# A change to a kernel

A Trainium2 kernel in raw Bass. Each change is traced through the code before it is run; then its result is given, and at the end why.

## The inputs

From the reference program:

~~~python
kernel_name = 'mk_metaformer_d4_conv_nchw256_r4_b543c5'
~~~

The reference program's inputs, by name, type and shape:

~~~text
x: float32 [8, 64, 32, 32]
L0_conv_bn_gamma: float32 [64]
L0_conv_bn_beta: float32 [64]
L0_conv_wk: float32 [64, 64]
L0_conv_bk: float32 [64]
L0_conv_wq: float32 [64, 64]
L0_conv_bq: float32 [64]
L0_conv_wv: float32 [64, 64]
L0_conv_bv: float32 [64]
L0_conv_w_fc1: float32 [2, 2]
L0_conv_b_fc1: float32 [2]
L0_conv_w_fc2: float32 [2, 2]
L0_conv_b_fc2: float32 [2]
L0_conv_w_se: float32 [2]
L0_conv_b_se: float32 []
L0_conv_w_rep: float32 [64, 64]
L0_conv_b_rep: float32 [64]
L0_ffn_gate_w: float32 [64, 16]
L0_ffn_gate_b: float32 [16]
L0_ffn_w1: float32 [16, 64, 128]
L0_ffn_w2: float32 [16, 64, 128]
L0_ffn_w3: float32 [16, 128, 64]
L1_conv_w1: float32 [16, 64]
L1_conv_w2: float32 [64, 16]
L1_conv_w_exp: float32 [8, 16]
L1_conv_weight: float32 [8, 64, 64, 3, 3]
L1_ffn_Wg: float32 [64, 8]
L1_ffn_bg: float32 [8]
L1_ffn_W1: float32 [8, 64, 256]
L1_ffn_b1: float32 [8, 256]
L1_ffn_W2: float32 [8, 256, 64]
L1_ffn_b2: float32 [8, 64]
L2_conv_conv_w: float32 [16, 64]
L2_conv_conv_b: float32 [16]
L2_conv_conv_k_w: float32 []
L2_conv_conv_k_b: float32 []
L2_conv_conv_k2_w: float32 []
L2_conv_conv_k2_b: float32 []
L2_conv_conv_kernel_w: float32 [25]
L2_conv_conv_kernel_b: float32 [25]
L2_conv_conv_kernel2_w: float32 [9]
L2_conv_conv_kernel2_b: float32 [9]
L2_conv_fuse_w: float32 [32, 16]
L2_conv_fuse_b: float32 [32]
L2_conv_adap_b: float32 [16]
L2_conv_atrous_b: float32 [16]
L2_ffn_Wg: float32 [64, 8]
L2_ffn_bg: float32 [8]
L2_ffn_W1: float32 [8, 64, 256]
L2_ffn_b1: float32 [8, 256]
L2_ffn_W2: float32 [8, 256, 64]
L2_ffn_b2: float32 [8, 64]
L3_conv_offset_w: float32 [18, 64, 3, 3]
L3_conv_offset_b: float32 [18]
L3_conv_deform_w: float32 [64, 64, 3, 3]
L3_conv_gn_gamma: float32 [64]
L3_conv_gn_beta: float32 [64]
L3_ffn_gate_w: float32 [64, 16]
L3_ffn_gate_b: float32 [16]
L3_ffn_w1: float32 [16, 64, 128]
L3_ffn_w2: float32 [16, 64, 128]
L3_ffn_w3: float32 [16, 128, 64]
~~~

## The kernel

This version passes the check below. Parts that the changes do not touch are left out, as marked.

~~~python
from contextlib import ExitStack
import numpy as np
import concourse.bass as bass
from concourse import mybir
ALU = mybir.AluOpType
ACT = mybir.ActivationFunctionType
F32 = mybir.dt.float32
F32R = mybir.dt.float32r
AX = mybir.AxisListType
P = 128
B, C, H, W = 8, 64, 32, 32
HALVES = 2
IMAGES = B // HALVES
PIX = H * W
N = IMAGES * PIX
TILES = N // P
BANK = 512
HEADS = 2
HK = C // HEADS
# ... lines 20 to 22 left out
        self.experts, self.hidden = experts, hidden
SWIGLU = Mixture(experts=16, hidden=128)
GELU = Mixture(experts=8, hidden=256)
CHUNK = BANK
CHUNKS = N // CHUNK
# ... lines 28 to 30 left out
def spread(ap, axis, count):
# ... lines 32 to 34 left out
def layer_norm(k, turn, eps, loads, router=None, stats=None):
    nc, x, xn = k.nc, k.x, k.xn
    WIDE = LN_TILES * P
    STEPS = N // WIDE
    ROWS = LN_TILES * HALVES
    t = turn * STEPS
    s, g = k.ln, k.gt
    with ExitStack() as ctx:
        def sb(name, shape):
            return ctx.enter_context(nc.sbuf_tensor(f"ln{turn}_{name}", shape, F32))
        def ps(name, shape):
            return ctx.enter_context(nc.psum_tensor(f"ln{turn}_{name}", shape, F32))
# ... lines 47 to 52 left out
        if router:
            top_two, w, tokens = router
# ... lines 55 to 57 left out
        def _(sp):
# ... lines 59 to 61 left out
            for to, source, semaphore in loads:
                sp.dma_start(to, source).then_inc(semaphore, 16)
# ... lines 64 to 71 left out
        def _(pe):
# ... lines 73 to 89 left out
            def scales(i):
                pe.wait_ge(s.scale, t + i + 1)
                if i >= 2:
                    pe.wait_ge(s.normed, t + i - 1)
                for q in range(LN_TILES):
                    last = pe.matmul(wide[:, i % 2, q * P:(q + 1) * P], k.rows[:, q * P:(q + 1) * P],
                                     scale[:, i % 2, :], start=True, stop=True)
                last.then_inc(s.wide, 1)
            def route(i):
                if i == 0:
                    pe.wait_ge(w.loaded, w.all)
                pe.wait_ge(s.normed, t + i + 1)
                for q in range(i * LN_TILES, (i + 1) * LN_TILES):
                    last = pe.matmul(raw[:, q, :], xn[:, q * P:(q + 1) * P], w.router[:], start=True, stop=True)
                last.then_inc(g.logits, 1)
            if turn == 0:
# ... lines 106 to 112 stand in the diff
                act.wait_ge(s.mean, t + i + 1)
                act.copy(xn[:, cols(i)], mean[:, i % 2, :]).then_inc(s.centred, 1)
                if i >= 2:
                    act.wait_ge(s.var, t + i - 1)
                act.activation(square[:, i % 2, :], mean[:, i % 2, :], ACT.Square).then_inc(s.squared, 1)
            def deviations(i):
                act.wait_ge(s.var, t + i + 1)
                if i >= 2:
                    act.wait_ge(s.scale, t + i - 1)
                act.activation(dev[:, i % 2, :], var[:, i % 2, 0:P], ACT.Sqrt,
                               bias=k.eps[eps][0:ROWS]).then_inc(s.dev, 1)
            def highs(i):
                act.wait_ge(s.normed, t + i + 1)
                act.copy(tokens[0][:, cols(i)], xn[:, cols(i)]).then_inc(g.high, 1)
            staggered(squares, deviations, *([highs] if router else []))
        if router:
            @block.gpsimd
            def _(pool):
                size = w.first.shape[1]
                pieces = [slice(i * size // STEPS, (i + 1) * size // STEPS) for i in range(STEPS)]
                pool.wait_ge(w.loaded, w.all)
                for i in range(STEPS):
                    pool.tensor_copy(w.high[:, pieces[i]], w.first[:, pieces[i]]).then_inc(g.w_high, 1)
# ... lines 136 to 143 left out
        def _(dve):
# ... lines 145 to 160 left out
            elif stats:
                def statistics(i):
                    dve.wait_ge(s.normed, t + i + 1)
                    ins = dve.bn_stats(stats[:, i, :], xn[:, cols(i)])
                    if i == STEPS - 1:
                        ins.then_inc(k.bn.stats, 1)
# ... lines 167 to 170 left out
class TopTwo:
    STEPS = 17
    def __init__(self, k, ctx, m):
        def sb(name, shape):
            return ctx.enter_context(k.nc.sbuf_tensor(f"gt{k.mixtures}_{name}", shape, F32))
        self.k, self.experts = k, m.experts
# ... lines 177 to 182 left out
    def done(self, dve, ins):
        self.step += 1
        ins.then_inc(self.k.gt.step, 1)
        dve.wait_ge(self.k.gt.step, self.step)
    def pick(self, dve, i):
        k, E, T = self.k, self.experts, self.tiles
# ... lines 189 to 191 left out
        self.done(dve, dve.tensor_tensor(equal[:], logits[:], spread(best[:], 2, E), ALU.is_equal))
        self.done(dve, dve.tensor_tensor(rank[:], equal[:], spread(k.countdown[:, 0:E], 1, T), ALU.mult))
        self.done(dve, dve.tensor_reduce(place[:], rank[:], AX.X, ALU.max))
        self.done(dve, dve.tensor_tensor(hot[:], rank[:], spread(place[:], 2, E), ALU.is_equal))
# ... lines 196 to 203 left out
    def gates(self, dve):
        k, E, T, small = self.k, self.experts, self.tiles, self.small
        dve.wait_ge(k.gt.exp, k.mixtures + 1)
        self.done(dve, dve.tensor_scalar(small[:, 2, :], small[:, 1, :], 1.0, None, ALU.add))
        self.done(dve, dve.reciprocal(small[:, 3, :], small[:, 2, :]))
        self.done(dve, dve.tensor_tensor(small[:, 2, :], small[:, 1, :], small[:, 3, :], ALU.mult))
        self.done(dve, dve.tensor_tensor(self.equal[:], self.one_hot[0][:], spread(small[:, 3, :], 2, E), ALU.mult))
        self.done(dve, dve.tensor_tensor(self.rank[:], self.one_hot[1][:], spread(small[:, 2, :], 2, E), ALU.mult))
        self.done(dve, dve.tensor_tensor(k.gate[:, 0:T * E].rearrange("p (t e) -> p t e", e=E), self.equal[:],
                                         self.rank[:], ALU.add))
        assert self.step == (k.mixtures + 1) * self.STEPS
def half(h):
# ... lines 216 to 221 stand in the diff
        self.k, self.E, self.s = k, E, k.mx
# ... lines 223 to 229 stand in the diff
                                self.own[:, i * CHUNK_TILES + q, :], self.k.identity[:])
        last.then_inc(self.s.turned.semaphore, 1)
    def keep(self, act, i, turned):
        self.s.turned.wait(act, i + 1)
# ... lines 234 to 259 stand in the diff
                self.store(sp, i - 1)
        if last_layer:
            self.store(sp, CHUNKS - 1)
            sp.wait_ge(k.stored, 16 * HALVES * CHUNKS)
    def store(self, sp, i):
        k = self.k
        self.s.added.wait(sp, self.E * (i + 1))
        j, at = i * CHUNK // PIX, i * CHUNK % PIX
        for h in range(HALVES):
            sp.dma_start(k.out[h * IMAGES + j, :, at:at + CHUNK], k.x[half(h), chunk(i)]).then_inc(k.stored, 16)
# ... lines 270 to 283 stand in the diff
    nc, x, s = k.nc, k.x, k.mx
    E = SWIGLU.experts
    SECOND, HIDDEN, OUT, GATED = 2, 2, 2, 3
    STEPS = CHUNKS * E
    name = f"mx{k.mixtures}_"
    weights = (w.high, w.low)
    def sb(n, shape):
        return ctx.enter_context(nc.sbuf_tensor(name + n, shape, F32))
    def ps(n, shape):
        return ctx.enter_context(nc.psum_tensor(name + n, shape, F32))
    hidden, gated = sb("hidden", [P, HIDDEN, HALVES, CHUNK]), sb("gated", [P, GATED, CHUNK])
    first, second = ps("first", [P, HALVES, CHUNK]), ps("second", [P, SECOND, HALVES, CHUNK])
    out = ps("out", [P, OUT, CHUNK])
    gates = Gates(k, ctx, E, name)
    block = ctx.enter_context(nc.Block())
    TURN_AT = 2
    def slot(n):
        i, e = n // E, n % E
        turns = min(CHUNKS - 1, i + (1 if e > TURN_AT else 0))
        return (n + turns + 1) % OUT
    def turn_slot(i):
        return 0 if i == 0 else (slot((i - 1) * E + TURN_AT) + 1) % OUT
    @block.tensor
    def _(pe):
        def first_layer(n):
# ... lines 309 to 321 stand in the diff
            s.hidden.wait(pe, n + 1)
            if n == 0:
                s.rows.wait(pe, 1)
            if n >= 2:
                s.gated.wait(pe, n - 1 if e != TURN_AT + 1 or i + 1 >= CHUNKS else n)
            if e == TURN_AT + 2 and i + 1 < CHUNKS:
                s.rows.wait(pe, i + 2)
            for h in range(HALVES):
                last = pe.matmul(out[half(h), slot(n), :], w.second[:, e * C:(e + 1) * C],
                                 hidden[:, n % HIDDEN, h, :], start=True, stop=True)
            last.then_inc(s.third.semaphore, 1)
        pe.wait_ge(k.gt.step, (k.mixtures + 1) * TopTwo.STEPS)
        gates.turn(pe, 0, out[:, turn_slot(0), :])
        for n in range(STEPS):
            first_layer(n)
            second_layer(n)
            if n >= 1:
                third_layer(n - 1)
                if (n - 1) % E == TURN_AT and (n - 1) // E + 1 < CHUNKS:
                    s.gated.wait(pe, n - 1)
                    gates.turn(pe, (n - 1) // E + 1, out[:, turn_slot((n - 1) // E + 1), :])
        third_layer(STEPS - 1)
    @block.scalar
    def _(act):
        top_two.exponential(act)
        gates.keep(act, 0, out[:, turn_slot(0), :])
        for n in range(STEPS):
            s.first.wait(act, n + 1)
            if n >= HIDDEN:
                s.third.wait(act, n - HIDDEN + 1)
            act.activation(hidden[:, n % HIDDEN], first[:], ACT.Silu).then_inc(s.act.semaphore, 1)
            if n % E == TURN_AT + 1 and n // E + 1 < CHUNKS:
                gates.keep(act, n // E + 1, out[:, turn_slot(n // E + 1), :])
    @block.vector
    def _(dve):
        def multiply(n):
            s.act.wait(dve, n + 1)
            s.second.wait(dve, n + 1)
            own = hidden[:, n % HIDDEN]
            dve.tensor_tensor(own, second[:, n % SECOND], own, ALU.mult).then_inc(s.hidden.semaphore, 1)
        def gate(n):
            s.third.wait(dve, n + 1)
            gates.wait(dve, n)
            if n >= GATED:
                s.added.wait(dve, n - GATED + 1)
            dve.tensor_tensor(gated[:, n % GATED, :], out[:, slot(n), :], gates.spread[:, n % gates.SLOTS, :],
                              ALU.mult).then_inc(s.gated.semaphore, 1)
        for i in range(2):
            top_two.pick(dve, i)
        top_two.gates(dve)
        for n in range(STEPS):
            multiply(n)
            if n >= 1:
                gate(n - 1)
# ... lines 376 to 382 stand in the diff
            place = x[:, chunk(n // E)]
            pool.tensor_tensor(place, place, gated[:, n % GATED, :], ALU.add).then_inc(s.added.semaphore, 1)
    @block.sync
    def _(sp):
        gates.serve(sp, last_layer)
    gates.count()
    for signal, count in ((s.first, STEPS), (s.act, STEPS), (s.second, STEPS), (s.hidden, STEPS), (s.third, STEPS)):
        signal.base += count
def mixture_gelu(k, ctx, w, tokens, top_two, last_layer):
# ... lines 392 to 398 stand in the diff
    def sb(n, shape):
        return ctx.enter_context(nc.sbuf_tensor(name + n, shape, F32))
# ... lines 401 to 467 stand in the diff
            e = n % E
            s.third.wait(dve, n + 1)
# ... lines 470 to 476 stand in the diff
            top_two.pick(dve, i)
        top_two.gates(dve)
        for n in range(STEPS):
# ... lines 480 to 486 stand in the diff
            place = x[:, chunk(n // E)]
            pool.tensor_tensor(place, place, gated[:, n % GATED, :], ALU.add).then_inc(s.added.semaphore, 1)
    @block.sync
    def _(sp):
        gates.serve(sp, last_layer)
    gates.count()
    for signal, count in ((s.first, STEPS * F), (s.act, STEPS * F), (s.third, STEPS)):
        signal.base += count
def conv0(k, layer, turn):
    nc, x, xn, s = k.nc, k.x, k.xn, k.c0
    QUADS = HALVES * HEADS
    GROUP = 4
    GROUPS = TILES // GROUP
    with ExitStack() as ctx:
        def sb(name, shape):
            return ctx.enter_context(nc.sbuf_tensor("c0_" + name, shape, F32))
        wk, wqv, cols = sb("wk", [P, P]), sb("wqv", [P, 2 * P]), sb("cols", [P, 5])
        bqv, wrep, fc = sb("bqv", [P, 2 * P]), sb("wrep", [HK, HEADS * C]), sb("fc", [1, 14])
        halves, quads, heads = sb("halves", [P, P]), sb("quads", [P, QUADS]), sb("heads", [P, P])
        gamma, beta, bk, b_rep, b_se = (cols[:, i:i + 1] for i in range(5))
        loads = layer_loads(k, [(wk, "c0_wk"), (wqv, "c0_wqv"), (cols, "c0_cols"), (wrep, "c0_wrep"), (fc, "c0_fc"),
                  (halves, "halves"), (quads, "quads"), (heads, "heads")], [(bqv, "c0_bqv")])
        assert LN_TILES * P == BANK
        stats = sb("stats", [P, N // BANK, 6])
        layer_norm(k, turn, 1e-6, loads, stats=stats)
# ... lines 512 to 519 left out
        context, rows = sb("context", [P, IMAGES, HK]), sb("rows", [P, IMAGES])
# ... lines 521 to 524 left out
        ps = ctx.enter_context(nc.psum_tensor("c0_ps", [P, 8, BANK], F32))
# ... lines 526 to 530 left out
        def _(pe):
# ... lines 532 to 544 left out
            for g in range(2 * GROUPS):
# ... lines 546 to 549 left out
                if g >= 2:
                    pe.wait_ge(s.turned, g - 1)
# ... lines 552 to 556 left out
                if g == GROUPS + 1:
                    pe.wait_ge(s.turned, GROUPS)
                    pe.wait_ge(s.key, N // BANK)
# ... lines 560 to 588 left out
            pe.wait_ge(s.turned, 2 * GROUPS)
# ... lines 590 to 601 left out
        def _(act):
# ... lines 603 to 614 left out
            for g in range(2 * GROUPS):
# ... lines 616 to 618 left out
                act.copy(to, ps[:, 6 + g % 2, :]).then_inc(s.turned, 1)
# ... lines 620 to 622 left out
        def _(dve):
            step = [0]
            def done(ins):
                step[0] += 1
                ins.then_inc(s.step, 1)
# ... lines 628 to 633 left out
            for g in range(GROUPS):
                dve.wait_ge(s.qv_ps, g + 1)
                b = 2 + 2 * (g % 2)
                dve.tensor_tensor(qv[:, g * GROUP:(g + 1) * GROUP, :],
                                  ps[:, b:b + 2, :].rearrange("p b (t c) -> p (b t) c", t=2),
                                  spread(bqv[:], 1, GROUP), ALU.add).then_inc(s.qv, 1)
# ... lines 640 to 656 left out
            dve.tensor_reduce(rows[:], context[:], AX.X, ALU.add).then_inc(s.small, 1)
# ... lines 658 to 661 left out
            for i, (wo, bo) in enumerate(((0, 4), (6, 10))):
# ... lines 663 to 668 left out
                ins = dve.tensor_tensor(tiny[:, 4 if i else 6, 0:16].rearrange("p (t m) -> p t m", m=HEADS),
# ... lines 670 to 674 left out
                else:
                    ins.then_inc(s.sigmoid, 1)
# ... lines 677 to 682 left out
            dve.tensor_copy(gate_row[:].rearrange("p (t c) -> p t c", c=HK),
                            spread(tiny[:, 1, 0:16], 2, HK)).then_inc(s.small, 1)
# ... lines 685 to 702 left out
def batch_norm(k, stats, halves, gamma, beta):
    nc, xn, s = k.nc, k.xn, k.bn
    with ExitStack() as ctx:
        own = ctx.enter_context(nc.sbuf_tensor("bn_own", [P, 4], F32))
        both = ctx.enter_context(nc.sbuf_tensor("bn_both", [P, 8], F32))
        ps = ctx.enter_context(nc.psum_tensor("bn_ps", [P, 2], F32))
        block = ctx.enter_context(nc.Block())
        @block.tensor
        def _(pe):
            pe.wait_ge(s.own, 1)
            pe.wait_ge(k.fetched_sem, k.fetched)
            pe.matmul(ps[:], halves[:], own[:, 0:2], start=True, stop=True).then_inc(s.both, 1)
# ... lines 715 to 720 left out
        def _(dve):
            step = [0]
            def done(ins):
                step[0] += 1
                ins.then_inc(s.step, 1)
# ... lines 726 to 729 left out
            dve.scalar_tensor_tensor(out=own[:, 1:2], in0=own[:, 2:3], scalar=own[:, 2:3], in1=own[:, 3:4],
                                     op0=ALU.mult, op1=ALU.add).then_inc(s.own, 1)
# ... lines 732 to 741 left out
def conv1(k, layer, turn):
    nc, x, xn, s = k.nc, k.x, k.xn, k.c1
    EXPERTS, RED, POOL, TAPS = 8, 16, 4, 9
# ... lines 745 to 749 left out
    RING = 4
    with ExitStack() as ctx:
        def sb(name, shape):
            return ctx.enter_context(nc.sbuf_tensor("c1_" + name, shape, F32))
        w1, w2, average = sb("w1", [P, HALVES * RED]), sb("w2", [HALVES * RED, P]), sb("average", [P, P])
        wexp, weight = sb("wexp", [P, EXPERTS * CELLS]), sb("weight", [P, EXPERTS, KERNEL])
        loads = layer_loads(k, [(average, "average"), (w1, "c1_w1"), (w2, "c1_w2"), (weight, "c1_weight")],
# ... lines 757 to 766 left out
        ps = ctx.enter_context(nc.psum_tensor("c1_ps", [P, RING, BANK], F32))
        tiny = ctx.enter_context(nc.psum_tensor("c1_tiny", [P, BANK], F32))
# ... lines 769 to 806 left out
        def _(dve):
            step = [0]
            def done(ins):
                step[0] += 1
                ins.then_inc(s.step, 1)
# ... lines 812 to 845 left out
def conv2(k, layer, turn):
    nc, x, xn, s = k.nc, k.x, k.xn, k.c2
    K, TAPS, A, ATAPS = 5, 25, 3, 9
# ... lines 849 to 851 left out
    with ExitStack() as ctx:
        def sb(name, shape):
            return ctx.enter_context(nc.sbuf_tensor("c2_" + name, shape, F32))
        w, cols = sb("w", [P, Q]), sb("cols", [P, 4])
        row = sb("row", [P, 2 * TAPS + 2 * ATAPS + 4])
        fuse = sb("fuse", [P, 2, P])
        conv_b, adap_b, atrous_b, fuse_b = (cols[:, i:i + 1] for i in range(4))
        loads = layer_loads(k, [(w, "c2_w"), (cols, "c2_cols"), (fuse, "c2_fuse")], [(row, "c2_row")])
# ... lines 860 to 924 left out
        def _(dve):
            step = [0]
            def done(ins):
                step[0] += 1
                ins.then_inc(s.step, 1)
# ... lines 930 to 943 left out
            for t in range(TAPS):
                view = f[:, t // K:t // K + H, t % K:t % K + W]
                if t == 0:
                    ins = dve.tensor_scalar(near[:], view, taps[:, 0:1], adap_b, ALU.mult, ALU.add)
                else:
                    dve.wait_ge(s.near, t)
                    ins = dve.scalar_tensor_tensor(out=near[:], in0=view, scalar=taps[:, t:t + 1], in1=near[:],
                                                   op0=ALU.mult, op1=ALU.add)
                ins.then_inc(s.near, 1)
# ... lines 953 to 958 left out
TAPS = 9
TILE_ROWS = P // W
# ... lines 961 to 963 left out
TAP_GROUP = 3
def conv3(k, layer, turn):
# ... lines 966 to 969 left out
    with ExitStack() as ctx:
        def sb(name, shape, dt=F32):
            return ctx.enter_context(nc.sbuf_tensor("c3_" + name, shape, dt))
        w_off, cols = sb("w_off", [P, TAPS, 4 * TAPS]), sb("cols", [P, 3])
        w_deform = sb("w_deform", [P, TAPS // TAP_GROUP, HALVES * TAP_GROUP * C])
        base, ints, pairs = sb("base", [P, 4 * TAPS]), sb("ints", [P, 2 * H + TILE_ROWS]), sb("pairs", [P, P])
        loads = layer_loads(k, [(w_off, "c3_w_off"), (cols, "c3_cols"), (w_deform, "c3_w_deform"), (base, "c3_base"),
# ... lines 977 to 992 left out
def start_at_one(k, semaphores):
    with ExitStack() as ctx:
        block = ctx.enter_context(k.nc.Block())
        @block.sync
        def _(sp):
            for semaphore in semaphores:
                sp.sem_inc(semaphore, 1)
def offsets(k, PAD, HALF, w_off, off_b, coords, flag):
    nc, xn, s = k.nc, k.xn, k.c3
    ROWS = 4 * TAPS
    LOW_ROW = 64
    PER_BANK = 8
    with ExitStack() as ctx:
        high, low = (ctx.enter_context(nc.sbuf_tensor(f"c3_padded_{n}", [P, IMAGES, PAD, PAD], F32R))
                     for n in ("high", "low"))
        w_parts = ctx.enter_context(nc.sbuf_tensor("c3_w_parts", [P, TAPS, LOW_ROW + ROWS], F32R))
        off = ctx.enter_context(nc.sbuf_tensor("c3_off", [ROWS, N], F32))
        reach = ctx.enter_context(nc.sbuf_tensor("c3_reach", [P, 4], F32))
        most = ctx.enter_context(nc.sbuf_tensor("c3_most", [1, 4], F32))
        ps = ctx.enter_context(nc.psum_tensor("c3_off_ps", [P, 2, BANK], F32))
        turned = ctx.enter_context(nc.psum_tensor("c3_turned", [P, 4, BANK], F32))
# ... lines 1014 to 1036 left out
        def _(pe):
# ... lines 1038 to 1049 left out
            for t in range(TILES):
# ... lines 1051 to 1053 left out
                if t % PER_BANK == PER_BANK - 1:
                    last.then_inc(s.turned, 1)
# ... lines 1056 to 1058 left out
        def _(dve):
            step = [0]
            def done(ins):
                step[0] += 1
                ins.then_inc(s.step, 1)
# ... lines 1064 to 1072 left out
            for c in range(N // BANK):
                dve.wait_ge(s.off_high, c + 1)
                own = off[:, c * BANK:(c + 1) * BANK]
                dve.tensor_tensor(own, own, ps[LOW_ROW:LOW_ROW + ROWS, c % 2, :], ALU.add).then_inc(s.off, 1)
            dve.wait_ge(s.turned, TILES // PER_BANK)
            rows = coords[:].rearrange("p t (n c) -> p t n c", c=2)[:, :, :, 0]
# ... lines 1079 to 1090 left out
def sample_near(k, w_deform, coords, base, ints, y):
# ... lines 1092 to 1094 left out
    ROWS = 2 * TILE_ROWS
    EDGE = REACH + 1
    BANKS, SLOTS, RING = 4, 4, 3
    ITEMS, SUBS, UNITS = TILES * HALVES, TILES * G, IMAGES * XTILES * G
    with ExitStack() as ctx:
        def sb(nm, shape, dt=F32):
            return ctx.enter_context(nc.sbuf_tensor(f"c3_near_{nm}", shape, dt))
        def ps(nm, shape):
            return ctx.enter_context(nc.psum_tensor(f"c3_near_{nm}", shape, F32))
# ... lines 1104 to 1107 left out
        weights = sb("weights", [P, SLOTS, TAP_GROUP, ROWS * W])
        matrix = sb("matrix", [P, HALVES, TAPS, 4, P])
        turned, values_ps = ps("turned", [P, BANKS, BANK]), ps("values_ps", [P, HALVES, BANK])
# ... lines 1111 to 1123 left out
        def _(pe):
# ... lines 1125 to 1135 left out
            def turn(n):
                ty = place_of(n)[1]
                pe.wait_ge(s.weights, HALVES * (n + 1))
                for t in range(TAP_GROUP):
                    c = n * TAP_GROUP + t
                    if c >= BANKS:
                        pe.wait_ge(s.matrix, c - BANKS + 1)
                    for h in range(HALVES):
                        for q in range(2):
                            at = (2 * h + (q if ty % 2 == 0 else 1 - q)) * P
                            last = pe.transpose(turned[:, c % BANKS, at:at + P],
                                                weights[:, (HALVES * n + h) % SLOTS, t, q * P:(q + 1) * P],
                                                k.identity[:])
                    last.then_inc(s.turned, 1)
            def multiply(j, q, g):
# ... lines 1151 to 1156 left out
                for t in range(TAP_GROUP):
# ... lines 1158 to 1160 left out
                    slot = 2 * (q % 2)
# ... lines 1162 to 1193 left out
        def _(act):
            def size(i):
                act.wait_ge(s.dist, i + 1)
                act.activation(dist[:, i % SLOTS], dist[:, i % SLOTS], ACT.Abs).then_inc(s.size, 1)
# ... lines 1198 to 1203 left out
            def keep(n):
                j, ty, g = place_of(n)
                if ty >= 1:
                    act.wait_ge(s.used, product(j, ty - 1, g) + 1)
                elif j >= 1:
                    act.wait_ge(s.used, product(j - 1, QTILES - 1, g) + 1)
                for t in range(TAP_GROUP):
                    c = n * TAP_GROUP + t
                    act.wait_ge(s.turned, c + 1)
                    own = matrix[:, :, g * TAP_GROUP + t, 1:3, :] if ty % 2 == 0 else matrix[:, :, g * TAP_GROUP + t, 0:4:3, :]
                    act.copy(own, turned[:, c % BANKS, :].rearrange("p (h b c) -> p h b c", h=HALVES,
                                                                    c=P)).then_inc(s.matrix, 1)
# ... lines 1216 to 1227 left out
        def _(pool):
            pool.wait_ge(s.position, 1)
            for i in range(ITEMS):
                tile, h = i // HALVES, i % HALVES
                if i >= SLOTS:
                    pool.wait_ge(s.hats, i - SLOTS + 1)
                own = position[:, tile, h * 2 * TAPS:(h + 1) * 2 * TAPS].rearrange("p (t c) -> p t c", c=2)
# ... lines 1235 to 1237 left out
                pool.tensor_tensor(dist[:, i % SLOTS, :, W:W + ROWS], spread(own[:, :, 0], 2, ROWS),
                                   spread(ints[:, start:start + ROWS], 1, TAPS), ALU.subtract).then_inc(s.dist, 1)
        @block.vector
        def _(dve):
            def hat(i):
                dve.wait_ge(s.size, i + 1)
                if i >= SLOTS:
                    dve.wait_ge(s.weights, HALVES * G * (i // HALVES - 1))
                dve.tensor_scalar(hats[:, i % SLOTS], dist[:, i % SLOTS], 1.0, 1.0,
                                  ALU.min, ALU.subtract).then_inc(s.hats, 1)
            def weigh(n, h):
                i, g = n // G * HALVES + h, n % G
                u = HALVES * n + h
                own = hats[:, i % SLOTS, g * TAP_GROUP:(g + 1) * TAP_GROUP, :]
                dve.wait_ge(s.hats, i + 1)
                if n >= 2:
                    dve.wait_ge(s.turned, TAP_GROUP * (n - 1))
                dve.tensor_tensor(weights[:, u % SLOTS].rearrange("p t (r c) -> p t r c", c=W),
                                  spread(own[:, :, W:W + ROWS], 3, W), spread(own[:, :, 0:W], 2, ROWS),
                                  ALU.mult).then_inc(s.weights, 1)
            def keep(j, b):
                dve.wait_ge(s.used, product(j, QTILES // 2 * (b + 1), G - 1) + 1)
                dve.tensor_copy(y[:, j * PIX + b * BANK:j * PIX + (b + 1) * BANK], acc[:, b, :]).then_inc(s.kept, 1)
            dve.tensor_tensor(position[:], coords[:], spread(base[:], 1, TILES), ALU.add).then_inc(s.position, 1)
# ... lines 1262 to 1280 left out
def sample_rest(k, blocks, w_deform, coords, base, ints, y, flag):
    nc, xn, s, name = k.nc, k.xn, k.c3_rest, "rest"
    items = [(ty, h, q0, q1) for ty in range(QTILES) for h in range(HALVES) for q0, q1 in blocks[ty]]
    first = [i == 0 or items[i - 1][:2] != it[:2] for i, it in enumerate(items)]
    last_of = [i + 1 == len(items) or items[i + 1][:2] != it[:2] for i, it in enumerate(items)]
    G = TAPS // TAP_GROUP
    ITEMS, STEPS, SUMS, VALUES = len(items), len(items) * G, HALVES * QTILES, XTILES * G
    VCOLS = TAP_GROUP * C
    RMAX = max(q1 - q0 + 1 for _, _, q0, q1 in items) * TILE_ROWS
    EDGE = REACH + 1
    assert ITEMS % 2 == 0 and STEPS % 2 == 0
    with ExitStack() as ctx:
        def sb(nm, shape, dt=F32):
            return ctx.enter_context(nc.sbuf_tensor(f"c3_{name}_{nm}", shape, dt))
# ... lines 1295 to 1299 left out
        weights = sb("weights", [P, 2, TAP_GROUP, RMAX * W])
        matrix = sb("matrix", [P, 2, TAP_GROUP, RMAX * W])
        turned = ctx.enter_context(nc.psum_tensor(f"c3_{name}_turned", [P, 2, TAP_GROUP, BANK], F32))
# ... lines 1303 to 1312 left out
        def _(pe):
# ... lines 1314 to 1322 left out
            def turn(j, n):
                q0, q1 = items[n // G][2:]
                pe.wait_ge(s.weights, 1 + j * STEPS + n + 1)
                pe.wait_ge(s.matrix, 1 + j * STEPS + max(n - 1, 0))
                for t in range(TAP_GROUP):
                    for q in range(q1 - q0 + 1):
                        last = pe.transpose(turned[:, n % 2, t, q * P:(q + 1) * P],
                                            weights[:, n % 2, t, q * P:(q + 1) * P], k.identity[:])
                last.then_inc(s.turned, 1)
# ... lines 1332 to 1356 left out
        def _(act):
            def body(j):
# ... lines 1359 to 1363 left out
                for n in range(STEPS):
                    q0, q1 = items[n // G][2:]
                    width = (q1 - q0 + 1) * P
                    act.wait_ge(s.turned, 1 + j * STEPS + n + 1)
                    act.wait_ge(s.used, 1 + j * STEPS + max(n - 1, 0))
                    act.copy(matrix[:, n % 2, :, 0:width], turned[:, n % 2, :, 0:width]).then_inc(s.matrix, 1)
            run(act, body)
        @block.gpsimd
        def _(pool):
            def body(j):
                pool.wait_ge(s.position, 1 + j + 1)
                for i, (ty, h, q0, q1) in enumerate(items):
                    pool.wait_ge(s.hats, 1 + j * ITEMS + max(i - 1, 0))
                    own = position[:, ty, h * 2 * TAPS:(h + 1) * 2 * TAPS].rearrange("p (t c) -> p t c", c=2)
                    rows = (q1 - q0 + 1) * TILE_ROWS
# ... lines 1379 to 1386 left out
        def _(dve):
            def body(j):
# ... lines 1389 to 1391 left out
                def negate(i):
                    dve.wait_ge(s.dist, 1 + j * ITEMS + i + 1)
                    dve.wait_ge(s.weights, 1 + j * STEPS + G * max(i - 1, 0))
                    own = dist[:, i % 2, :, 0:used(i)]
# ... lines 1396 to 1401 left out
                def weigh(n):
                    i, g = n // G, n % G
                    rows = used(i) - W
                    own = hats[:, i % 2, g * TAP_GROUP:(g + 1) * TAP_GROUP, :]
                    dve.wait_ge(s.hatted, 1 + j * ITEMS + i + 1)
                    dve.wait_ge(s.turned, 1 + j * STEPS + max(n - 1, 0))
                    dve.tensor_tensor(
                        weights[:, n % 2, :, 0:rows * W].rearrange("p t (r c) -> p t r c", c=W),
                        spread(own[:, :, W:W + rows], 3, W), spread(own[:, :, 0:W], 2, rows),
                        ALU.mult).then_inc(s.weights, 1)
                def keep(i):
                    ty, h = items[i][:2]
                    dve.wait_ge(s.used, 1 + j * STEPS + (i + 1) * G)
                    place = y[half(h), bass.ds(j * PIX + ty * P, P)]
                    source = sum_ps[half(h), (ty * HALVES + h) % 2, 0:P]
                    dve.tensor_tensor(place, place, source, ALU.add).then_inc(s.summed, 1)
# ... lines 1418 to 1421 left out
                dve.tensor_tensor(position[:], coords[:, bass.ds(j * QTILES, QTILES), :],
                                  spread(base[:], 1, QTILES), ALU.add).then_inc(s.position, 1)
# ... lines 1424 to 1439 left out
def group_norm(k, y, pairs, gamma, beta):
    nc, x, s = k.nc, k.x, k.c3
    STATS = PIX // BANK
    with ExitStack() as ctx:
        def sb(name, shape):
            return ctx.enter_context(nc.sbuf_tensor("gn_" + name, shape, F32))
        stats, own = sb("stats", [P, IMAGES * STATS, 6]), sb("own", [P, IMAGES, 4])
# ... lines 1447 to 1450 left out
        def _(pe):
            pe.wait_ge(s.own, 1)
            pe.matmul(mean_ps[:], pairs[:], own[:, :, 0:2], start=True, stop=True).then_inc(s.group, 1)
# ... lines 1454 to 1462 left out
        def _(dve):
            step = [k.c3_steps]
            def done(ins):
                step[0] += 1
                ins.then_inc(s.gn_step, 1)
# ... lines 1468 to 1476 left out
            dve.tensor_tensor(own[:, :, 1], own[:, :, 1], own[:, :, 3], ALU.add).then_inc(s.own, 1)
# ... lines 1478 to 1490 left out
def load_image(k, sp, j):
    for h in range(HALVES):
        sp.dma_start(k.x[h * C:(h + 1) * C, j * PIX:(j + 1) * PIX],
                     k.ins["x"][h * IMAGES + j]).then_inc(k.image_loaded[j], 16)
def load_first(k):
    nc = k.nc
    with ExitStack() as ctx:
        block = ctx.enter_context(nc.Block())
        @block.sync
        def _(sp):
            sp.dma_start(k.centring[:], k.ins["centring"]).then_inc(k.constants, 16)
            load_image(k, sp, 0)
            for to, name in ((k.shifted, "shifted"), (k.rows, "rows")):
                sp.dma_start(to[:], k.ins[name]).then_inc(k.constants, 16)
# ... lines 1505 to 1509 left out
def store_image(k, sp, j):
    for h in range(HALVES):
        sp.dma_start(k.out[h * IMAGES + j], k.x[h * C:(h + 1) * C, j * PIX:(j + 1) * PIX]).then_inc(k.stored, 16)
def layer_loads(k, copies, rows):
    k.fetched += 16 * (len(copies) + len(rows))
    loads = [(to[:], k.ins[name], k.fetched_sem) for to, name in copies]
    loads += [(to[:], k.ins[name].partition_broadcast(P), k.fetched_sem) for to, name in rows]
    return loads + pending_loads(k)
def pending_loads(k):
    loads, k.loads = k.loads, []
    return loads
def mixture_loads(k, layer):
    w, ins = k.w, k.ins
    swiglu = layer in (0, 3)
    m = SWIGLU if swiglu else GELU
    E = m.experts
    w.first = w.first_room[:, 0:2 * P * E]
# ... lines 1527 to 1536 left out
def ffn(k, layer, turn, last_layer):
# ... lines 1538 to 1540 left out
    with ExitStack() as ctx:
        def split(name, columns):
            return [ctx.enter_context(k.nc.sbuf_tensor(f"{name}_{part}{layer}", [P, columns], F32R))
                    for part in ("high", "low")]
        tokens = split("tokens", N)
# ... lines 1546 to 1572 left out
class Counted:
    def __init__(self, semaphore):
        self.semaphore, self.base = semaphore, 0
    def wait(self, engine, count):
        engine.wait_ge(self.semaphore, self.base + count)
class MixtureSignals:
    def __init__(self, new):
        self.turned = Counted(new("mx_turned"))
        self.rows = Counted(new("mx_rows"))
        self.posted = Counted(new("mx_posted"))
        self.gate = [Counted(new(f"mx_gate{i}")) for i in range(Gates.SLOTS)]
        self.first = Counted(new("mx_first"))
        self.act = Counted(new("mx_act"))
        self.second = Counted(new("mx_second"))
        self.hidden = Counted(new("mx_hidden"))
        self.third = Counted(new("mx_third"))
        self.gated = Counted(new("mx_gated"))
# ... lines 1590 to 1593 left out
        self.own = new("bn_own")
# ... lines 1595 to 1611 left out
        self.turned = new("c0_turned")
# ... lines 1613 to 1658 left out
        self.turned = new("c3_turned")
# ... lines 1660 to 1662 left out
        self.own = new("c3_own")
# ... lines 1664 to 1676 left out
        self.weights = new("near_weights")
        self.turned = new("near_turned")
# ... lines 1679 to 1683 left out
class SampleSignals:
    def __init__(self, new, name):
# ... lines 1686 to 1692 left out
        self.weights = new(f"{name}_weights")
        self.turned = new(f"{name}_turned")
        self.matrix = new(f"{name}_matrix")
        self.used = new(f"{name}_used")
        self.summed = new(f"{name}_summed")
        self.all = [self.staged, self.position, self.values_ps, self.values, self.dist, self.hats, self.hatted,
                    self.weights, self.turned, self.matrix, self.used, self.summed]
def build(nc, ins, out, plan):
    with ExitStack() as ctx:
        def sb(name, shape, dt=F32):
            return ctx.enter_context(nc.sbuf_tensor(name, shape, dt))
        def new(name):
            return ctx.enter_context(nc.semaphore(name))
        k = Network()
        k.nc, k.ins, k.out = nc, ins, out
# ... lines 1708 to 1714 stand in the diff
        k.rows = sb("rows", [HALVES * LN_TILES, LN_TILES * P])
        k.countdown = sb("countdown", [P, SWIGLU.experts])
        k.eps = {e: sb(f"eps{i}", [P, 1]) for i, e in enumerate((1e-5, 1e-6))}
        k.constants, k.more_constants = new("constants"), new("more_constants")
        k.image_loaded = [new(f"image{j}_loaded") for j in range(IMAGES)]
        k.stored = ctx.enter_context(nc.semaphore("stored"))
        k.ln = LayerNormSignals(new)
        k.gt = GateSignals(new)
        k.mx = MixtureSignals(new)
        k.w = Weights()
        k.w.first_room = sb("w_first", [P, 2 * P * SWIGLU.experts])
        k.w.second = sb("w_second", [P, C * SWIGLU.experts])
        k.w.router_room = sb("w_router", [P, HALVES * SWIGLU.experts])
# ... lines 1728 to 1733 stand in the diff
        k.fetched_sem = ctx.enter_context(nc.semaphore("fetched"))
        k.fetched = 0
        k.bn = BatchNormSignals(new)
        k.c0 = Conv0Signals(new)
        k.c1 = Conv1Signals(new)
        k.c2 = Conv2Signals(new)
        k.c3 = Conv3Signals(new)
        k.c3_steps = 0
        k.c3_near, k.c3_rest = NearSignals(new), SampleSignals(new, "rest")
# ... lines 1743 to 1748 stand in the diff
            if layer != ready:
                k.loads += mixture_loads(k, layer)
                ready = layer
            if what == "ffn":
                ffn(k, layer, turn, last_layer=(place == len(plan) - 1))
                turn += 1
            else:
                turn = what(k, layer, turn)
def lay_out(inputs):
    f = lambda n: np.ascontiguousarray(inputs[n])
    stack = lambda a: np.concatenate([a, a], axis=0)
    def diagonal(a):
        z = np.zeros_like(a)
        return np.concatenate([np.concatenate([a, z], axis=1), np.concatenate([z, a], axis=1)])
    c = {
        "x": f("x").reshape(B, C, PIX),
        "average": diagonal(np.full((C, C), 1.0 / C, np.float32)),
        "centring": diagonal(np.eye(C, dtype=np.float32) - np.float32(1.0 / C)),
        "identity": np.eye(P, dtype=np.float32),
        "rows": np.repeat(np.eye(HALVES * LN_TILES, dtype=np.float32), C, axis=1),
        "shifted": np.concatenate([np.zeros((P, 2 * LN_TILES - 2)), diagonal(np.full((C, 1), 1.0 / C)),
# ... lines 1770 to 1775 stand in the diff
    c["c0_bqv"] = np.concatenate([f(p + "bq"), f(p + "bq"), f(p + "bv"), f(p + "bv")])
    c["c0_cols"] = np.stack([stack(f(p + n)) for n in ("bn_gamma", "bn_beta", "bk", "b_rep")]
                            + [np.broadcast_to(f(p + "b_se"), (P,))], axis=1)
    c["c0_wrep"] = f(p + "w_rep").T.reshape(HEADS, HK, C).transpose(1, 0, 2).reshape(HK, HEADS * C)
    c["c0_fc"] = np.concatenate([f(p + n).reshape(-1) for n in
                                 ("w_fc1", "b_fc1", "w_fc2", "b_fc2", "w_se")]).reshape(1, 14)
    c["halves"] = np.tile(np.eye(C, dtype=np.float32) / HALVES, (HALVES, HALVES))
    c["quads"] = np.repeat(np.eye(HALVES * HEADS, dtype=np.float32), HK, axis=0) / (HK * HK)
    c["heads"] = diagonal(np.tile(np.eye(HK, dtype=np.float32), (HEADS, HEADS)))
    p = "L1_conv_"
    c["c1_w1"] = diagonal(f(p + "w1").T)
    c["c1_w2"] = diagonal(f(p + "w2").T)
    c["c1_wexp"] = f(p + "w_exp").reshape(-1)
    weight = f(p + "weight")
    c["c1_weight"] = stack(weight.transpose(2, 0, 3, 4, 1).reshape(C, weight.shape[0], 9 * C))
    p = "L2_conv_conv_"
    c["c2_w"] = diagonal(f(p + "w").T)
    c["c2_row"] = np.concatenate([f(p + n).reshape(-1) for n in (
        "kernel_w", "kernel_b", "kernel2_w", "kernel2_b", "k_w", "k_b", "k2_w", "k2_b")])
    p = "L2_conv_"
    c["c2_cols"] = np.stack([np.tile(f(p + n), B) for n in ("conv_b", "adap_b", "atrous_b")]
                            + [np.tile(f(p + "fuse_b"), 2 * HALVES)], axis=1)
    fw = f(p + "fuse_w").T
    near, far = np.concatenate([fw, np.zeros_like(fw)], axis=1), np.concatenate([np.zeros_like(fw), fw], axis=1)
# ... lines 1800 to 1810 left out
    base = np.stack([(at // W)[:, None] + 0 * tap[None], (at % W)[:, None] - 1 + (tap % 3)[None]], axis=2)
# ... lines 1812 to 1814 left out
    for layer in (0, 3):
        p = f"L{layer}_ffn_"
        E = SWIGLU.experts
        first = np.stack([f(p + "w1"), f(p + "w2")], axis=1)
# ... lines 1819 to 1824 left out
        E = GELU.experts
# ... lines 1826 to 1833 left out
def kernel(**inputs):
# ... lines 1835 to 1838 left out
    ins = {name: nc.dram_tensor(f"in_{name}", a.shape, mybir.dt.from_np(a.dtype), kind="ExternalInput").ap()
# ... lines 1840 to 1844 left out
~~~

## The check

Each version is built for the chip and then run in the instruction-level simulator with its race detector on. The run must end, and the outputs must be finite and agree with the reference within bounds. A version can fail by a data race, a semaphore race, a deadlock, NaN or inf, wrong values, a read of memory that it has not written, or a refusal by the build. The simulator fills memory that was never written with NaN and refuses most reads of bytes that still belong to an earlier tile.

## Change 1, to the kernel above

~~~diff
--- before.py
+++ after.py
@@ -106,7 +106,7 @@
                 pe.wait_ge(k.constants, k.constants_all)
             staggered(means, variances, scales, *([route] if router else []))
             if turn == 0:
-                pe.wait_ge(k.more_constants, 16 * 2)
+                pe.wait_ge(k.more_constants, 16 * 4)
         @block.scalar
         def _(act):
             def squares(i):
@@ -216,6 +216,7 @@
     return slice(h * C, (h + 1) * C)
 def chunk(i):
     return slice(i * CHUNK, (i + 1) * CHUNK)
+AHEAD = 3
 class Gates:
     SLOTS = 4
     def __init__(self, k, ctx, E, name):
@@ -223,7 +224,8 @@
         self.spread = ctx.enter_context(k.nc.sbuf_tensor(name + "gates", [P, self.SLOTS, CHUNK], F32))
         self.own = k.gate[:, 0:HALVES * TILES * E].rearrange("p (t w) -> p t w", w=HALVES * E)
         self.rows = k.xn[0:HALVES * E, :]
-        self.board = k.board[0:HALVES * E, :]
+        self.boards = [board[0:HALVES * E, :] for board in k.boards]
+        self.places = k.places[E]
     def turn(self, pe, i, turned):
         for q in range(CHUNK_TILES):
             last = pe.transpose(turned[0:HALVES * self.E, q * P:(q + 1) * P],
@@ -234,26 +236,23 @@
         act.copy(self.rows[:, chunk(i)], turned[0:HALVES * self.E, :]).then_inc(self.s.rows.semaphore, 1)
     def post(self, sp, i):
         self.s.rows.wait(sp, i + 1)
-        sp.dma_start(self.board[:, chunk(i)], self.rows[:, chunk(i)]).then_inc(self.s.posted.semaphore, 16)
-    def spread_out(self, sp, n):
+        sp.dma_start(self.boards[i], self.rows[:, chunk(i)]).then_inc(self.s.posted.semaphore, 16)
+    def spread_out(self, pool, n):
         i, e = n // self.E, n % self.E
         if e == 0:
-            self.s.posted.wait(sp, 16 * (i + 1))
+            self.s.posted.wait(pool, 16 * (i + 1))
         if n >= self.SLOTS:
-            self.s.gated.wait(sp, n - self.SLOTS + 1)
-        for h in range(HALVES):
-            row = h * self.E + e
-            sp.dma_start(self.spread[half(h), n % self.SLOTS, :],
-                         self.board[row, chunk(i)].partition_broadcast(C)).then_inc(
-                             self.s.gate[n % self.SLOTS].semaphore, 16)
+            self.s.gated.wait(pool, n - self.SLOTS + 1)
+        pool.indirect_dma_start(self.spread[:, n % self.SLOTS, :], None, self.boards[i],
+                                bass.IndirectOffsetOnAxis(ap=self.places[:, e:e + 1], axis=0)).then_inc(
+                                    self.s.gate[n % self.SLOTS].semaphore, 16)
     def wait(self, dve, n):
-        self.s.gate[n % self.SLOTS].wait(dve, 16 * HALVES * (n // self.SLOTS + 1))
+        self.s.gate[n % self.SLOTS].wait(dve, 16 * (n // self.SLOTS + 1))
     def serve(self, sp, last_layer):
         k, s, E = self.k, self.s, self.E
         self.post(sp, 0)
         for n in range(CHUNKS * E):
             i, e = n // E, n % E
-            self.spread_out(sp, n)
             if e == E // 2 and i + 1 < CHUNKS:
                 self.post(sp, i + 1)
             if last_layer and e == E // 2 and i >= 1:
@@ -270,14 +269,14 @@
     def count(self):
         s, steps = self.s, CHUNKS * self.E
         for gate in s.gate:
-            gate.base += 16 * HALVES * (steps // self.SLOTS)
+            gate.base += 16 * (steps // self.SLOTS)
         for signal, count in ((s.turned, CHUNKS), (s.rows, CHUNKS), (s.posted, 16 * CHUNKS), (s.gated, steps),
                               (s.added, steps)):
             signal.base += count
 def split_product(pe, out, weights, w_own, tokens, t_own):
     for p, (w, t) in enumerate(((0, 0), (0, 1), (1, 0))):
         for h in range(HALVES):
-            last = pe.matmul(out[h], weights[w][half(h), w_own], tokens[t][half(h), t_own],
+            last = pe.matmul(out[:, h, :], weights[w][half(h), w_own], tokens[t][half(h), t_own],
                              start=(p == 0), stop=(p == 2))
     return last
 def mixture_swiglu(k, ctx, w, tokens, top_two, last_layer):
@@ -309,13 +308,13 @@
             e = n % E
             if n >= 1:
                 s.act.wait(pe, n)
-            split_product(pe, [first[:, h, :] for h in range(HALVES)], weights, slice(2 * e * P, (2 * e + 1) * P),
+            split_product(pe, first, weights, slice(2 * e * P, (2 * e + 1) * P),
                           tokens, chunk(n // E)).then_inc(s.first.semaphore, 1)
         def second_layer(n):
             e = n % E
             if n >= SECOND:
                 s.hidden.wait(pe, n - SECOND + 1)
-            split_product(pe, [second[:, n % SECOND, h, :] for h in range(HALVES)], weights, slice((2 * e + 1) * P, (2 * e + 2) * P),
+            split_product(pe, second[:, n % SECOND], weights, slice((2 * e + 1) * P, (2 * e + 2) * P),
                           tokens, chunk(n // E)).then_inc(s.second.semaphore, 1)
         def third_layer(n):
             i, e = n // E, n % E
@@ -376,7 +375,11 @@
         gate(STEPS - 1)
     @block.gpsimd
     def _(pool):
+        for n in range(AHEAD):
+            gates.spread_out(pool, n)
         for n in range(STEPS):
+            if n + AHEAD < STEPS:
+                gates.spread_out(pool, n + AHEAD)
             s.gated.wait(pool, n + 1)
             if n >= 1:
                 s.added.wait(pool, n)
@@ -392,7 +395,7 @@
     nc, x, s = k.nc, k.x, k.mx
     E = GELU.experts
     F = GELU.hidden // P
-    BLOCKS, HIDDEN, OUT, GATED = 3, 4, 2, 3
+    HIDDEN, OUT, GATED = 2, 2, 3
     STEPS = CHUNKS * E
     name = f"mx{k.mixtures}_"
     weights = (w.high, w.low)
@@ -401,67 +404,56 @@
     def ps(n, shape):
         return ctx.enter_context(nc.psum_tensor(name + n, shape, F32))
     hidden, gated = sb("hidden", [P, HIDDEN, F, HALVES, CHUNK]), sb("gated", [P, GATED, CHUNK])
-    first, out = ps("first", [P, BLOCKS, HALVES, CHUNK]), ps("out", [P, OUT, CHUNK])
+    first, out = ps("first", [P, F, HALVES, CHUNK]), ps("out", [P, OUT, CHUNK])
+    turned = ps("turned", [P, CHUNK])
     gates = Gates(k, ctx, E, name)
     block = ctx.enter_context(nc.Block())
-    TURN_AT = 3
-    def slot(n):
-        i, e = n // E, n % E
-        turns = min(CHUNKS - 1, i + (1 if e > TURN_AT else 0))
-        return (n + turns + 1) % OUT
-    def turn_slot(i):
-        return 0 if i == 0 else (slot((i - 1) * E + TURN_AT) + 1) % OUT
     @block.tensor
     def _(pe):
         def first_layer(n):
             e = n % E
             for f in range(F):
-                own = n * F + f
-                if own >= BLOCKS:
-                    s.act.wait(pe, own - BLOCKS + 1)
-                split_product(pe, [first[:, own % BLOCKS, h, :] for h in range(HALVES)], weights, slice((e * F + f) * P, (e * F + f + 1) * P),
+                if n >= 1:
+                    s.act.wait(pe, (n - 1) * F + f + 1)
+                split_product(pe, first[:, f], weights, slice((e * F + f) * P, (e * F + f + 1) * P),
                               tokens, chunk(n // E)).then_inc(s.first.semaphore, 1)
         def second_layer(n):
-            i, e = n // E, n % E
-            if n == 0:
-                s.rows.wait(pe, 1)
-            if n >= 2:
-                s.gated.wait(pe, n - 1 if e != TURN_AT + 1 or i + 1 >= CHUNKS else n)
-            if e == TURN_AT + 2 and i + 1 < CHUNKS:
-                s.rows.wait(pe, i + 2)
+            e = n % E
+            if n >= OUT:
+                s.gated.wait(pe, n - OUT + 1)
             for f in range(F):
                 s.act.wait(pe, n * F + f + 1)
                 for h in range(HALVES):
-                    last = pe.matmul(out[half(h), slot(n), :], w.second[:, (e * F + f) * C:(e * F + f + 1) * C],
+                    last = pe.matmul(out[half(h), n % OUT, :], w.second[:, (e * F + f) * C:(e * F + f + 1) * C],
                                      hidden[:, n % HIDDEN, f, h, :], start=(f == 0), stop=(f == F - 1))
             last.then_inc(s.third.semaphore, 1)
-            if e == TURN_AT and i + 1 < CHUNKS:
-                s.gated.wait(pe, n)
-                gates.turn(pe, i + 1, out[:, turn_slot(i + 1), :])
+        def turn(i):
+            if i >= 1:
+                s.rows.wait(pe, i)
+            gates.turn(pe, i, turned)
         pe.wait_ge(k.gt.step, (k.mixtures + 1) * TopTwo.STEPS)
-        gates.turn(pe, 0, out[:, turn_slot(0), :])
-        for n in range(0, STEPS, 2):
+        turn(0)
+        for n in range(STEPS):
             first_layer(n)
-            first_layer(n + 1)
-            if n >= 2:
-                second_layer(n - 2)
+            if n >= 1:
                 second_layer(n - 1)
-        second_layer(STEPS - 2)
+            if n % E == 1 and n // E + 1 < CHUNKS:
+                turn(n // E + 1)
         second_layer(STEPS - 1)
     @block.scalar
     def _(act):
         top_two.exponential(act)
-        gates.keep(act, 0, out[:, turn_slot(0), :])
+        gates.keep(act, 0, turned)
         for n in range(STEPS):
             e = n % E
             for f in range(F):
                 s.first.wait(act, n * F + f + 1)
                 if n >= HIDDEN and f == 0:
                     s.third.wait(act, n - HIDDEN + 1)
-                act.activation(hidden[:, n % HIDDEN, f], first[:, (n * F + f) % BLOCKS], ACT.Gelu,
+                act.activation(hidden[:, n % HIDDEN, f], first[:, f], ACT.Gelu,
                                bias=w.bias1[:, e * F + f:e * F + f + 1]).then_inc(s.act.semaphore, 1)
-            if n % E == TURN_AT + 2 and n // E + 1 < CHUNKS:
-                gates.keep(act, n // E + 1, out[:, turn_slot(n // E + 1), :])
+            if n % E == 2 and n // E + 1 < CHUNKS:
+                gates.keep(act, n // E + 1, turned)
     @block.vector
     def _(dve):
         def gate(n):
@@ -470,7 +462,7 @@
             gates.wait(dve, n)
             if n >= GATED:
                 s.added.wait(dve, n - GATED + 1)
-            dve.scalar_tensor_tensor(out=gated[:, n % GATED, :], in0=out[:, slot(n), :], scalar=w.bias2[:, e:e + 1],
+            dve.scalar_tensor_tensor(out=gated[:, n % GATED, :], in0=out[:, n % OUT, :], scalar=w.bias2[:, e:e + 1],
                                      in1=gates.spread[:, n % gates.SLOTS, :], op0=ALU.add,
                                      op1=ALU.mult).then_inc(s.gated.semaphore, 1)
         for i in range(2):
@@ -480,7 +472,11 @@
             gate(n)
     @block.gpsimd
     def _(pool):
+        for n in range(AHEAD):
+            gates.spread_out(pool, n)
         for n in range(STEPS):
+            if n + AHEAD < STEPS:
+                gates.spread_out(pool, n + AHEAD)
             s.gated.wait(pool, n + 1)
             if n >= 1:
                 s.added.wait(pool, n)
@@ -1708,7 +1704,8 @@
         k.x = sb("x", [P, N])
         k.xn = sb("xn", [P, N])
         k.gate = sb("gate", [P, HALVES * TILES * SWIGLU.experts])
-        k.board = nc.dram_tensor("gate_board", (HALVES * SWIGLU.experts, N), F32, kind="Internal").ap()
+        k.boards = [nc.dram_tensor(f"gate_board{i}", (HALVES * SWIGLU.experts, CHUNK), F32, kind="Internal").ap()
+                    for i in range(CHUNKS)]
         k.centring = sb("centring", [P, P])
         k.identity = sb("identity", [P, P])
         k.shifted = sb("shifted", [P, 2 * HALVES * LN_TILES])
@@ -1728,6 +1725,8 @@
         k.w.router_bias_room = sb("w_router_bias", [P, SWIGLU.experts])
         k.w.bias1 = sb("w_bias1", [P, 2 * GELU.experts])
         k.w.bias2 = sb("w_bias2", [P, GELU.experts])
+        k.places = {m.experts: sb(f"places{m.experts}", [P, m.experts], mybir.dt.uint32)
+                    for m in (SWIGLU, GELU)}
         k.w.loaded = ctx.enter_context(nc.semaphore("w_loaded"))
         k.w.all = 0
         k.mixtures = 0
@@ -1743,6 +1742,7 @@
         load_first(k)
         k.loads = [(k.identity[:], ins["identity"], k.more_constants),
                    (k.countdown[:], ins["countdown"], k.more_constants)]
+        k.loads += [(k.places[m.experts][:], ins[f"places{m.experts}"], k.more_constants) for m in (SWIGLU, GELU)]
         turn = 0
         ready = None
         for place, (what, layer) in enumerate(plan):
@@ -1770,6 +1770,9 @@
                                    np.zeros((P, 2 * LN_TILES))], axis=1).astype(np.float32),
         "countdown": np.broadcast_to(np.arange(SWIGLU.experts, 0, -1, dtype=np.float32), (P, SWIGLU.experts)),
     }
+    for m in (SWIGLU, GELU):
+        E = m.experts
+        c[f"places{E}"] = (np.repeat(np.arange(HALVES), C)[:, None] * E + np.arange(E)[None]).astype(np.uint32)
     p = "L0_conv_"
     c["c0_wk"] = diagonal(f(p + "wk").T)
     c["c0_wqv"] = np.concatenate([diagonal(f(p + "wq").T), diagonal(f(p + "wv").T)], axis=1)
~~~

### Trace

**Step 1. The diff, hunk by hunk.**
- `layer_norm`: PE's turn-0 wait on `more_constants` goes from 32 to 64.
- `AHEAD = 3` is new.
- `Gates.__init__`: one DRAM `board` becomes `boards`, one per chunk. `places` is new.
- `post`, `spread_out`, `wait`, `serve`: SP still posts. Pool now gathers with one indirect DMA per step, so a gate slot counts 16 instead of 32.
- `count`: the gate base is 16 per use.
- `split_product`: indexes `out[:, h, :]`, with both swiglu calls adapted.
- Swiglu Pool: three `spread_out` calls ahead, then one per iteration.
- GELU: `first` is [P,2,2,512], `hidden` has 2 slots, and `turned` gets its own bank. The PE and ACT order changes, and Pool changes as in swiglu.
- `build` and `lay_out`: `boards`, `places16`, `places8` and two more loads.

**Step 2. Constants.** Are `places` written before Pool reads them? `k.loads` holds identity, countdown and two places, 4 × 16 = 64, which matches the new PE wait. That wait is in the first layer norm's block, before any mixture block. `"places16"` and `"places8"` are created under the names that `build` reads. The wait in the diff closes this.

**Step 3. Indirect operands.** `places[:, e:e+1]` is [128,1] uint32 in SBUF. Its value is h·E+e: at most 31 for E=16 in a 32-row board, and at most 15 for E=8 in the 16-row view. Each index moves a 512-float row into `spread[:, slot, :]`, [128,512]. Partitions 0–63 get h=0 and 64–127 get h=1, as the old two broadcasts did. Indirect DMA belongs to GpSimd, and each destination element is named once. In bounds and legal.

**Step 4. Spread slots.** `spread_out(n)` waits `gated >= n-3`, so gate step n-4 has finished with slot n%4. n=4 waits 1, n=64 waits 61, n=127 waits 124. The next DMA on a slot's semaphore is issued only after DVE has passed the previous count. CHUNKS=8, so the steps are 128 or 64, giving a base growth of 512 or 256. Clean on both the data and the semaphore.

**Step 5. GELU PSUM.** `first` takes 4 banks, `out` 2 and `turned` 1: 7 of 8. Block (n,f) is rewritten after `act >= (n-1)*2+f+1`, exactly its last reader. `out[n%2]` is rewritten after `gated >= n-1`, so gate n-2 has read it. `hidden[n%2]` is written after `third >= n-1`, so second_layer(n-2) has read it. `turned` is rewritten in `turn(i)` after `rows >= i`, so `keep(i-1)` has read it. No bank is shared wrongly.

**Step 6. GELU progress.** PE runs turn(0), first(0), first(1), second(0), turn(1), first(2), second(1) and so on. ACT at n=2 needs `first >= 5` and `third >= 1`; both are reachable, and then keep(1) finds `turned >= 2`. Pool issues gather 8 in iteration 5 and needs post(1). SP issues post(1) after `rows >= 2`, which depends on nothing at or past Pool's iteration 5. The last iterations skip `spread_out` once n+3 ≥ 64. In the last layer, `store(i-1)` needs `added >= E*i`, while post(i+1) is already issued ahead of it. No cycle.

**Step 7. The moved wait on `posted`.** The old `spread_out` ran on SP, so `posted.wait(sp, 16*(i+1))` stood on SP between post(i) and post(i+1). It is now on Pool. SP's own sequence is post(0), then at e = E/2 post(1), guarded only by `self.s.rows.wait(sp, i + 1)`, here `rows >= 2`. Does `rows >= 2` imply that Pool has passed `posted >= 16`?

Swiglu: before turn(1), at n=3, PE does `s.gated.wait(pe, n - 1)`, that is 2. gated 2 needs DVE gates 0 and 1, gate 0 needs gather 0, and gather 0 was issued after Pool's `posted >= 16`. For chunk i the wait is `gated >= 16i+2`, which covers gather 16i. The order holds transitively.

GELU, chunk 0: turn(1) follows second_layer(0), which has no gated wait because n < OUT. turn(1) itself waits only `rows >= 1`. ACT's keep(1) follows n=2, which waits `first` and `third >= 1`, neither depending on DVE gates or Pool. So `rows >= 2` has no path from post(0)'s completion or from Pool's wait. Post(0) and post(1) can be in flight together on `posted`.

GELU, middle, i=3: turn(4) at n=25 follows second_layer(24), which waits `gated >= 23`, meaning gate 22 is done. Gate 22 needs gather 22, issued in Pool iteration 19, and `added >= 20`. Pool's wait `posted >= 64` stands before gather 24, in iteration 21, after adds 19 and 20. gated 23 does not imply it. The last pair, i=6 with post(7), has the same shape: PE holds only `gated >= 47`, while the wait for chunk 6 precedes gather 48.

**Step 8. What that means.** Pool's `posted >= 16` can be met by part of post(0)'s sixteen +1s and part of post(1)'s. The Trainium skill's DMA page says that two DMAs in flight sharing one semaphore can pass a wait before the first has landed, and that being on one issuing queue gives no completion order. Gather 0 could then read `boards[0]` before post(0) has written all of its rows. By timing, post(0) takes about 2 µs while PE has about six split products to run before keep(1), so the mixed count is unlikely to happen in one run. The ordering is still absent from the program, and a race detector looks for that order rather than luck.

**Step 9. Does anything else restore it?** The old GELU turn had `s.gated.wait(pe, n)`, n=3 in chunk 0, which also covered gather 0. It was removed with TURN_AT. SP's `added` waits exist only in `store` for the last layer, after post(i+1). Nothing printed on SP waits for `posted` any more.

**Step 10. Remaining places.** `rows[:, chunk(i)]` is written by keep(i) and read by post(i), on disjoint chunks. `boards[i]` is written once per mixture, and blocks separate mixtures. SBUF growth is 24 words per partition, while `hidden` shrinks by half in GELU. `split_product` gets a [P,2,512] view in each case.

**Step 11. Weighing.** Values, space, slots and progress all close. The one open fault is the `posted` semaphore in the GELU mixture: its increments from post(i) and post(i+1) are unordered with Pool's wait for post(i). The forecast is a semaphore race. A pass stays possible if the detector follows only the executed timing or treats SP's two DMAs as completing in order.

Verdict before the run: it fails with a semaphore race (chance of passing: 30 in 100).

### Result

The version failed with a semaphore race.

~~~text
SemaphoreRace: SP (I-9057) increments semaphore 123:mx_posted from 144 to 160 and is not ordered after Pool (I-8603)'s wait for it >= 144, which can be met by SP (I-9055) (incremented it to 144) and also by this update: on hardware the wait may pass after either.
~~~

## Trying a fix

Step 7 found this. The first mixture leaves `posted` at 128, so Pool's wait for 144 is GELU's chunk 0; I-9055 is `post(0)`, and I-9057 is `post(1)`, taking it to 160. `post` must order each transfer after its predecessor's completion, on SP, for every chunk.

~~~diff
--- before.py
+++ after.py
@@ -237,4 +237,6 @@
     def post(self, sp, i):
         self.s.rows.wait(sp, i + 1)
+        if i >= 1:
+            self.s.posted.wait(sp, 16 * i)
         sp.dma_start(self.boards[i], self.rows[:, chunk(i)]).then_inc(self.s.posted.semaphore, 16)
     def spread_out(self, pool, n):
~~~

SP issues `post(i)` only after all 16 * i earlier increments, so its own increment is ordered after those that Pool's wait counts. The transfer waited for is already issued and needs nothing further from SP, so no cycle forms. Between mixtures, Pool's last `posted` wait and the block's end supply the order. Gate slots and PSUM reuse still recount cleanly; the risk is a fault later in the run that the first one hid. Chance of passing: 88 in 100.

The patched version passed the check.

The pass confirms the ordering in the simulator; the patched version was not run on a chip. The patch cures the fault and gives up only the overlap of two posts. The try's statement "`post` must order each transfer after its predecessor's completion, on SP, for every chunk" is too strong: order after Pool's wait would also serve, and swiglu already had that through `gated`.

## Why change 1 failed

An increment that a wait did not count is safe when it is ordered after the wait, or after the increments that the wait counted. The checker's message demands such an order. Before the change, SP's own `posted` wait stood between one post and the next. The Trainium skill's DMA page gives the hazard on a chip, where a gather could read gate rows that an earlier mixture left in the board. How often a chip would do so was not tried.

The trace in hindsight. The forecast before the first run was right. Step 7 decided it: it separated swiglu, where `gated` 2 covers gather 0, from GELU, where `rows >= 2` has no path from Pool's wait. Recounted and correct: `gated >= 23` at `second_layer(24)`, gather 24 in iteration 21, `gated >= 47` for the last pair. Step 9 rightly named the lost GELU wait. Step 8's view that the mixed count is unlikely is a timing guess, and no run tests it. The result settles the doubt in step 11 whether the checker follows the program's order or only executed timing: it objected to the missing order. The pass of the patched version, which keeps the gathers, slots and banks, supports steps 3 to 6 in the simulator.

To carry over. When a wait on a shared DMA semaphore moves from the issuing queue to another engine, check in every user of the shared code that the next DMA on that semaphore is still issued only after that wait has passed, or after the increments that it counts have landed; here one mixture kept such a chain through `gated` and the other lost it.
